# A change to a kernel

A Trainium2 kernel in raw Bass. Each change is traced through the code before it is run; then its result is given, and at the end why.

## The inputs

The reference program's inputs, by name, type and shape:

~~~text
L0_attn_x: float32 [4, 256, 256]
L0_attn_Wq: float32 [128, 256]
L0_attn_Wk: float32 [128, 256]
L0_attn_Wv: float32 [256, 256]
L0_attn_Wog: float32 [256, 256]
L0_attn_Wig: float32 [8, 256]
L0_attn_big: float32 [8]
L0_attn_Wfg: float32 [8, 256]
L0_attn_bfg: float32 [8]
L0_attn_gamma: float32 [8, 32]
L0_attn_Wout: float32 [256, 256]
L0_ffn_router_w: float32 [16, 256]
L0_ffn_expert_bias: float32 [16]
L0_ffn_gate_proj: float32 [16, 256, 224]
L0_ffn_up_proj: float32 [16, 256, 224]
L0_ffn_down_proj: float32 [16, 224, 256]
L1_attn_Wq: float32 [128, 256]
L1_attn_Wk: float32 [128, 256]
L1_attn_Wkg1: float32 [16, 256]
L1_attn_Wkg2: float32 [128, 16]
L1_attn_bkg2: float32 [128]
L1_attn_Wv: float32 [256, 256]
L1_attn_Wg: float32 [256, 256]
L1_attn_bg: float32 [256]
L1_attn_Wo: float32 [256, 256]
L1_ffn_gate_weight: float32 [32, 256]
L1_ffn_gate_up_proj: float32 [32, 192, 256]
L1_ffn_down_proj: float32 [32, 256, 96]
L1_ffn_layer_alpha: float32 []
~~~

## The kernel

This version passes the check below. Parts that the changes do not touch are left out, as marked.

~~~python
import itertools
from contextlib import ExitStack
import concourse.bass as bass
from concourse import mybir
ALU = mybir.AluOpType
ACT = mybir.ActivationFunctionType
F32 = mybir.dt.float32
# ... lines 8 to 16 stand in the diff
    NT = T // P
    KD = D // P
    TB = S // P
# ... lines 20 to 30 left out
    EPS_LN = 1e-5
    TAU = 0.05
    E0, I0 = a["gateup0"].shape[0], a["gateup0"].shape[2] // 2
# ... lines 34 to 39 left out
    with ExitStack() as ctx:
        def sb(name, shape, dt=F32):
            return ctx.enter_context(nc.sbuf_tensor(name, shape, dt))
        def sem(name):
            return ctx.enter_context(nc.semaphore(name))
# ... lines 45 to 50 stand in the diff
        zb = sb("zb", [P, BANK], BF16)
        head_masks = sb("head_masks", [P, 4])
        gate_b = sb("gate_b", [P, 2])
# ... lines 54 to 58 left out
        bg = sb("bg", [1, D])
        wkg2 = sb("wkg2", [16, P])
        iota_e = sb("iota_e", [P, E1])
        first8 = sb("first8", [P, 8])
        sums = sb("sums", [P, E0 + E1 + NH1])
        wr_sum = sums[:, 0:E0 + E1]
        head_sum = sums[:, E0 + E1:E0 + E1 + NH1]
# ... lines 66 to 71 stand in the diff
        XL = sb("XL", [P, KD, T], F32R)
        HTH, HTL = XH, XL
        OGATE = sb("OGATE", [P, NT, D])
# ... lines 75 to 78 left out
        FA_WORDS = KD * T + KD * W0C + VXC + DV0 + 2 * T + KD * D + 2 * BANK
        SQ = sb("SQ", [P, 4, D])
        FA = sb("FA", [P, FA_WORDS])
        at = 0
        def take(n):
            nonlocal at
            at += n
            return FA[:, at - n:at]
# ... lines 87 to 95 left out
        DEC = take(T)
        KT = take(T)
        STATE = take(2 * T).rearrange("p (s t) -> p s t", s=2)
# ... lines 99 to 104 stand in the diff
        W0H = RA[:, 0:KD * W0C].rearrange("p (k n) -> p k n", k=KD)
        W0L = RA[:, KD * W0C:2 * KD * W0C].rearrange("p (k n) -> p k n", k=KD)
        VTH = RA[:, 0:KD * T].rearrange("p (k t) -> p k t", k=KD)
        VTL = RA[:, KD * T:2 * KD * T].rearrange("p (k t) -> p k t", k=KD)
# ... lines 109 to 116 left out
        WRT = sb("WRT", [P, KD, E0 + E1])
        WRC = E0 + E1
# ... lines 119 to 124 stand in the diff
        NMH = sb("NMH", [P, S], F32R)
        NML = sb("NML", [P, S])
        NMD = sb("NMD", [P, 3 * P], F32R)
        BGH, BGL = NMH[0:1, 0:D], NMD[0:1, 0:D]
        ATF = sb("ATF", [P, 2, TB, P])
        EW = sb("EW", [P, 2, 3 * P])
        WW = sb("WW", [P, 3, 3 * P])
        st = sb("st", [P, NT, 6])
        mv = sb("mv", [P, NT, 2])
        rstd = sb("rstd", [P, NT])
        rv = sb("rv", [P, NT])
        nb = sb("nb", [P, NT])
# ... lines 137 to 143 left out
        EQ = sb("EQ", [P, NT, E1])
        rsum = sb("rsum", [P, NT])
# ... lines 146 to 151 stand in the diff
        t3 = sb("t3", [P, NT, 8])
        CW = sb("CW", [P, NT, E1])
        MG = KD * 2 * I0
        MD = 2 * D
        EG = sb("EG", [P, 2, MG])
        ED = sb("ED", [P, 2, MD])
        EGH = sb("EGH", [P, 2, MG], F32R)
        EGL = sb("EGL", [P, 2, MG], F32R)
        EDH = sb("EDH", [P, 2, MD], F32R)
        EDL = sb("EDL", [P, 2, MD], F32R)
        round_mark = sb("round_mark", [P, 3])
        SIL = sb("SIL", [P, 2, 256])
        WEIGHTS = [WW[:, 0, :], WW[:, 1, :], WW[:, 2, :], SIL[:].rearrange("p a c -> p (a c)")[:, 0:3 * P]]
        MI = 3 * P
        HH = SQ[:].rearrange("p a d -> p (a d)")[:, 0:2 * MI].rearrange("p (s c) -> p s c", s=2)
        EHH = sb("EHH", [P, 2, MI], F32R)
        EHL = sb("EHL", [P, 2, MI], F32R)
        ld_const = sem("ld_const")
# ... lines 170 to 177 left out
        ld_exp = [sem("ld_exp0"), sem("ld_exp1")]
# ... lines 179 to 185 left out
        pool_chain = sem("pool_chain")
# ... lines 187 to 197 left out
        w_split = sem("w_split")
# ... lines 199 to 222 left out
        tp_done = sem("tp_done")
        hi_done = sem("hi_done")
        lo_done = sem("lo_done")
        y_done = sem("y_done")
        ln_var = sem("ln_var")
        ln_rstd = sem("ln_rstd")
        ln_bias = sem("ln_bias")
        x_dve = sem("x_dve")
        x_act = sem("x_act")
# ... lines 232 to 236 left out
        exp_split = sem("exp_split")
# ... lines 238 to 243 left out
        dn_done = sem("dn_done")
# ... lines 245 to 258 left out
        s_done = sem("s_done")
        qs_done = sem("qs_done")
# ... lines 261 to 266 stand in the diff
            def link(self, ins):
                ins.then_inc(self.s, 1)
                self.n += 1
                self.eng.wait_ge(self.s, self.n)
            def mark(self, ins):
                ins.then_inc(self.s, 1)
                self.n += 1
                return self.n
            def need(self, n):
                self.eng.wait_ge(self.s, n)
# ... lines 277 to 281 left out
        def wait_x(eng, n, t):
            eng.wait_ge(x_act if t // 2 % 2 else x_dve, n * (NT // 2) + 2 * (t // 4) + t % 2 + 1)
        class Moe:
# ... lines 285 to 297 left out
            def buffers(self, par):
                flat = lambda x: x[:].rearrange("p a c -> p (a c)")
                if self.parts == 1:
                    g = [x[:, par, 0:self.gcols] for x in (EG, EGH, EGL)]
                    d = [x[0:self.IP, par, 0:self.dcols] for x in (ED, EDH, EDL)]
                elif par == 0:
                    g = [flat(x)[:, 0:self.gcols] for x in (EG, EGH, EGL)]
                    d = [flat(x)[:, 0:self.dcols] for x in (ED, EDH, EDL)]
                else:
                    n = self.gcols
                    g = [FA[:, 0:n], RA[:, 0:n], RA[:, n:2 * n]]
                    d = [FA[:, GLA_WORDS:GLA_WORDS + self.dcols], RA[:, 2 * n:2 * n + self.dcols],
# ... lines 310 to 317 stand in the diff
        def run_units(eng, m, now, later, between=None):
            base = UB[m.n]
            def step(pos, u, have_past):
                for j in range(max(m.parts, len(later))):
# ... lines 322 to 333 left out
            with eng.Fori(1, m.total // m.body) as i:
                for pos in range(m.body):
                    step(pos, i * m.body + (base + pos), True)
            for pos in range(max(lag for _, lag in later)):
# ... lines 338 to 343 stand in the diff
        HEADS_AT, SQUARE_AT, SUMS_AT = (4, 5), (5, 6), (6, 7)
        HEAD_ORDER = (0, 3, 1, 2, 4, 7, 5, 6)
        block = ctx.enter_context(nc.Block())
        @block.sync
        def _(sp):
            sp.dma_start(XT, a["xT"].rearrange("(k p) t -> p k t", p=P)).then_inc(ld_xt, 16)
            sp.dma_start(W0T, a["w0T"].rearrange("(k p) n -> p k n", p=P)).then_inc(ld_w0, 16)
            consts = [(ident[:], a["ident"]), (identb[:], a["identb"]), (futb[:], a["futb"]),
# ... lines 352 to 358 stand in the diff
            sp.dma_start(WRT[:], a["wrT"].rearrange("(k p) n -> p k n", p=P)).then_inc(ld_wr, 16)
# ... lines 360 to 365 stand in the diff
                gate_up, src = (a["gateup0"], a["down0"]) if m.n == 0 else (a["gateup1"], a["down1"])
                land_g, _, _, land_d, _, _ = m.buffers(par)
                sp.dma_start(land_g.rearrange("p (k c) -> p k c", k=KD),
                             gate_up[bass.ds(e, 1)].rearrange("o (k p) i -> p (o k) i", p=P)
                             ).then_inc(ld_exp[par], 16)
                sp.dma_start(land_d.rearrange("p (c d) -> p c d", d=D),
                             src[bass.ds(e, 1)].rearrange("o (c p) d -> p (o c) d", p=m.IP)
                             ).then_inc(ld_exp[par], 16)
# ... lines 374 to 386 left out
        def _(pool):
# ... lines 388 to 390 left out
            def split(hi, lo, src):
                ch.link(pool.tensor_scalar(hi, src, 1.0, 0.0, ALU.mult, ALU.add))
                return pool.tensor_tensor(lo, src, hi.bitcast(F32), ALU.subtract)
            pool.wait_ge(ld_w0, 16)
            pool.tensor_scalar(W0H[:, :, Q0:Q0 + 2 * P], W0T[:, :, Q0:Q0 + 2 * P], 1.0, 0.0, ALU.mult, ALU.add
                               ).then_inc(w0_hi, 1)
# ... lines 397 to 403 stand in the diff
            split(WO0H[:], WO0L[:], WO0T).then_inc(w_split, 1)
            pool.wait_ge(ld_wr, 16)
            split(WRS[:, :, 0:WRC], WRS[:, :, WRC:2 * WRC], WRT[:]).then_inc(w_split, 1)
            pool.wait_ge(v_centred, 2)
            split(W1H[:], W1L[:], W1T).then_inc(w_split, 1)
            pool.wait_ge(ld_wo1, 16)
            split(WO1H[:], WO1L[:], WO1T).then_inc(w_split, 1)
# ... lines 411 to 413 left out
            def split_expert(m, par, loaded, free_at, ordinal):
                pool.wait_ge(ld_exp[par], loaded)
                if free_at is not None:
                    pool.wait_ge(dn_done, free_at)
                pool.tensor_tensor(round_mark[:, 0:1], round_mark[:, 1:2], round_mark[:, 2:3], ALU.add)
                g, gh, gl, d, dh, dl = m.buffers(par)
                pool.tensor_scalar(gh, g, 1.0, 0.0, ALU.mult, ALU.add).then_inc(pool_chain, 1)
                pool.tensor_scalar(dh, d, 1.0, 0.0, ALU.mult, ALU.add).then_inc(pool_chain, 1)
                pool.wait_ge(pool_chain, ordinal * 2 + (chained + 2))
                pool.tensor_tensor(gl, g, gh.bitcast(F32), ALU.subtract)
                pool.tensor_tensor(dl, d, dh.bitcast(F32), ALU.subtract
                                   ).then_inc(exp_split, 1)
            split(BGH, BGL, bg[:]).then_inc(w_split, 1)
            chained = ch.n
            loads = 16 * 2
# ... lines 429 to 440 stand in the diff
                if v >= 2:
                    pool.wait_ge(qs_used, v - 1)
                c = slice(BANK if v == DV1 - 1 else 0, T)
                pool.tensor_tensor(QS[:, v % 2, c], STATE[:, v % 2, c], QT[:, c], ALU.mult).then_inc(qs_done, 1)
# ... lines 445 to 450 left out
        def _(act):
            ch = Counter(act, act_chain)
            warmed = itertools.count()
            def warm(func):
                c = next(warmed)
                act.activation(act_scratch[:, c:c + 1], ident[:, 0:1], func)
# ... lines 457 to 483 left out
            for u in range((B + 1) * NH0):
                b, h = u // NH0, u % NH0
                if b < B:
# ... lines 487 to 491 left out
                    act.activation(EW[:, u % 2, S:S + P], bank(u % 2)[:, S:S + P], ACT.Exp,
                                   bias=ATF[:, 0, 1, c:c + 1]).then_inc(e_ready, 1)
# ... lines 494 to 500 left out
            def head_rstd(n, nh):
                warm(ACT.Sqrt)
                act.wait_ge(var_ready, n + 1)
                act.activation(hr[:, :, 0:nh], hr[:, :, 0:nh], ACT.Sqrt).then_inc(rstd_ready, 1)
            def hi_parts(n, dst):
                for p in range(NT // 2):
                    act.wait_ge(tp_done, n * (NT // 2) + p + 1)
                    act.activation(dst[:, :, p * 2 * P:(p + 1) * 2 * P].rearrange("p k (t c) -> p t k c", t=2),
# ... lines 509 to 517 stand in the diff
                                       bias=nb[:, t:t + 1], scale=rstd[:, t:t + 1]).then_inc(x_act, 1)
                warm(ACT.Exp)
            def evacuate_logits(n):
                act.wait_ge(rt_mm, 3 * n + 1)
                act.activation(LT[:, 0:BANK], bank(0)[0:2 * WRC, :], ACT.Copy).then_inc(lt_read, 1)
            def router_exp(n, E):
                act.wait_ge(rt_max, n + 1)
                act.activation(PR[:, :, 0:E], LG[:, :, 0:E], ACT.Exp).then_inc(rt_exp, 1)
                warm(ACT.Silu)
            def moe_act(m):
                IP, I = m.IP, m.I
                def silu(pos, u, j):
                    s, q = (pos * m.parts + j) % 2, m.part(u, j)
                    act.wait_ge(gu_done, q + 1)
                    wait_past(act, h_ready, q - 1)
                    act.activation(SIL[:, s, 0:I], bank(s)[:, 0:I], ACT.Silu).then_inc(sil_done, 1)
                def hi(pos, u):
                    s = pos % 2
                    act.wait_ge(ht_done, u + 1)
# ... lines 537 to 551 stand in the diff
            def value_hi(k, b0):
                for hf in range(2):
                    act.wait_ge(vt_mm, 2 * k + hf + 1)
                    act.activation(VTH[:, k, hf * BANK:(hf + 1) * BANK], bank(b0 + hf), ACT.Copy).then_inc(vt_hi, 1)
# ... lines 556 to 590 left out
            moe_act(MOES[1])
            layernorm(3, XA)
        @block.vector
# ... lines 594 to 599 stand in the diff
            def weights_lo(c0, cn):
                dve.tensor_tensor(W0L[:, :, c0:c0 + cn], W0T[:, :, c0:c0 + cn],
                                  W0H[:, :, c0:c0 + cn].bitcast(F32), ALU.subtract).then_inc(x0_split, 1)
            dve.wait_ge(w0_hi, 1)
            weights_lo(Q0, 2 * P)
            def centre_values(view, nh):
# ... lines 606 to 608 left out
                ch.link(ins)
                ch.link(dve.tensor_scalar(acc, acc, -1.0 / (D // nh), None, ALU.mult))
                for k in range(KD):
# ... lines 612 to 618 stand in the diff
            dve.wait_ge(w0_hi, 2)
            weights_lo(O0, D)
            dve.wait_ge(w0v_hi, 1)
# ... lines 622 to 696 left out
            def lo_parts(n, dst, hi):
                for p in range(NT // 2):
                    dve.wait_ge(hi_done, n * (NT // 2) + p + 1)
                    ap = lambda x: x[:, :, p * 2 * P:(p + 1) * 2 * P].rearrange("p k (t c) -> p t k c", t=2)
                    for t in range(2):
                        ins = dve.tensor_tensor(ap(dst)[:, t], bank(p).rearrange("p (t k c) -> p t k c", t=2, k=KD)[:, t],
                                                ap(hi).bitcast(F32)[:, t], ALU.subtract)
                    ins.then_inc(lo_done, 1)
            def layernorm(n, dst, y, count):
                for p in range(NT // 2):
                    dve.wait_ge(y, count(p))
                    for t in (2 * p, 2 * p + 1):
                        stats = ch.mark(dve.bn_stats(st[:, t, :], bank(4 + p)[:, (t % 2) * D:(t % 2 + 1) * D]))
                ch.need(stats)
                for t in range(NT):
                    ins = dve.bn_aggr(mv[:, t, :], st[:, t, :])
# ... lines 713 to 719 stand in the diff
                    if t // 2 % 2 == 0:
                        dve.tensor_scalar(dst[:, t, :], bank(4 + t // 2)[:, (t % 2) * D:(t % 2 + 1) * D],
                                          mv[:, t, 0:1], rstd[:, t:t + 1], ALU.subtract, ALU.mult).then_inc(x_dve, 1)
# ... lines 723 to 768 left out
            def combine(m, i):
# ... lines 770 to 781 left out
                if i % 3 == 0:
                    ins = dve.tensor_tensor(eq, iota_e[:, e0:e1].unsqueeze(1).unsqueeze(3).broadcast_to(shape),
                                            each(tif[:]), ALU.is_equal)
                elif i % 3 == 1:
                    ins = dve.tensor_tensor(eq, eq, each(t2[:]), ALU.mult)
# ... lines 787 to 790 left out
            def moe_dve(m):
                I, IP = m.I, m.IP
                W = I // m.pair
                def gate_up(pos, u, part):
# ... lines 795 to 799 left out
                    for j in range(m.pair):
# ... lines 801 to 807 left out
                        ins = dve.scalar_tensor_tensor(
# ... lines 809 to 811 left out
                def lo(pos, u):
                    s = pos % 2
                    dve.wait_ge(hhi_done, u + 1)
                    c = slice(0, m.IC * P)
                    dve.tensor_tensor(EHL[0:IP, s, c], bank(2 + s)[0:IP, c], EHH[0:IP, s, c].bitcast(F32),
# ... lines 817 to 836 stand in the diff
                                  ALU.add).then_inc(g_read, 1)
            halves = [slice(hf * BANK, (hf + 1) * BANK) for hf in range(2)]
# ... lines 839 to 883 left out
            for p in range(NT // 2):
                dve.wait_ge(o_mm, p + 1)
                o = bank(p).rearrange("p (t v h) -> p t h v", t=2, v=DV1)
                for t in range(2):
                    ins = dve.tensor_tensor(OGATE[:, 2 * p + t, :].rearrange("p (h v) -> p h v", h=NH1), o[:, t],
# ... lines 889 to 904 left out
        def _(pe):
            def mm3(o, lhs, rhs, start, stop):
                n = 3 * len(lhs)
                i = 0
                for (lh, ll), (rh, rl) in zip(lhs, rhs):
                    for l, r in ((lh, rh), (lh, rl), (ll, rh)):
                        ins = pe.matmul(o, l, r, start=start and i == 0, stop=stop and i == n - 1,
                                        skip_group_check=True)
                        i += 1
                return ins
            def xs(t):
                return [(XH[:, k, t * P:(t + 1) * P], XL[:, k, t * P:(t + 1) * P]) for k in range(KD)]
            def xm(hf):
                return [(XH[:, k, hf * BANK:(hf + 1) * BANK], XL[:, k, hf * BANK:(hf + 1) * BANK]) for k in range(KD)]
            def ws(wh, wl, c, n):
                return [(wh[:, k, c:c + n], wl[:, k, c:c + n]) for k in range(KD)]
# ... lines 921 to 934 left out
            for g, c in ((2, Q0), (4, K0)):
                for hf in range(2):
                    mm3(bank(g + hf), ws(W0H, W0L, c, P), xm(hf), True, True).then_inc(qk_mm, 1)
            pe.wait_ge(x0_split, 3)
            for t in range(NT):
                if t >= 2:
                    pe.wait_ge(vo_done, t - 1)
                mm3(bank(6 + t % 2), xs(t), ws(W0H, W0L, 0, 2 * D), True, True).then_inc(vo_mm, 1)
            def gates_to_tokens(src, dst):
# ... lines 944 to 950 stand in the diff
            def decays(u):
                r = bank(u % 2)
# ... lines 953 to 958 left out
                pe.matmul(own, identb[:], futb[:].unsqueeze(1).broadcast_to([P, 2, P]), start=False, stop=True,
                          skip_group_check=True).then_inc(r_ready, 1)
            def scores(p):
# ... lines 962 to 964 left out
                for tt, c0 in enumerate((0, S)):
                    for u in (2 * p, 2 * p + 1):
                        h = HEAD_ORDER[u % NH0]
                        rows = slice(32 * (h // 2), 32 * (h // 2) + 32)
# ... lines 969 to 1052 left out
            def moe_pe(m):
# ... lines 1054 to 1057 left out
                def gate_up(pos, u, j):
                    s, par = (pos * m.parts + j) % 2, pos // m.units
                    if pos % m.units == 0 and j == 0:
                        first = (u - (base + pos)) // m.units if not isinstance(u, int) else 0
                        pe.wait_ge(exp_split, first + (EB[m.n] + par + 1))
                    wait_past(pe, h_ready, m.part(u, j) - 1)
                    wh, wl = [x.rearrange("p (k c) -> p k c", k=KD)[:, :, j * 2 * I:(j + 1) * 2 * I]
                              for x in m.buffers(par)[1:3]]
                    ins = mm3(bank(s)[:, 0:2 * I], xs(pos % m.units), ws(wh, wl, 0, 2 * I), True, True)
                    ins.then_inc(gu_done, 1)
                def turn(pos, u):
                    s = pos % 2
                    pe.wait_ge(h_ready, m.part(u, m.parts - 1) + 1)
                    wait_past(pe, hlo_done, u - 1)
                    for j in range(IC):
                        ins = pe.transpose(bank(2 + s)[0:IP, j * P:(j + 1) * P], HH[:, s, j * IP:(j + 1) * IP], ident[:])
                    ins.then_inc(ht_done, 1)
                def down(pos, u):
                    s, par = pos % 2, pos // m.units
                    pe.wait_ge(hlo_done, u + 1)
                    t = pos % m.units
                    lhs = [(EHH[0:IP, s, c * P:(c + 1) * P], EHL[0:IP, s, c * P:(c + 1) * P]) for c in range(IC)]
                    dh, dl = m.buffers(par)[4:6]
                    rhs = [(dh[:, c * D:(c + 1) * D], dl[:, c * D:(c + 1) * D]) for c in range(IC)]
                    ins = mm3(bank(4 + t // 2)[:, (t % 2) * D:(t % 2 + 1) * D], lhs, rhs, False, True)
# ... lines 1083 to 1088 stand in the diff
            transposes(0, HC, lambda t: pe.wait_ge(gated, t + 1))
            pe.wait_ge(w_split, 1)
            project(0, WO0H, WO0L)
# ... lines 1092 to 1098 stand in the diff
                for hf in range(2):
                    if after is not None:
                        pe.wait_ge(*after(hf))
                    mm3(bank(b0 + hf), ws(W1H, W1L, c, P), xm(hf), True, True).then_inc(done, 1)
            feature_major(4, Z1, g_mm, lambda hf: (lo_done, 2 * (NT // 2) + 2 * (hf + 1)))
            for hf in range(2):
                mm3(bank(hf), ws(W1H, W1L, V1, P), xm(hf), True, True).then_inc(vt_mm, 1)
# ... lines 1106 to 1197 left out
def kernel(**inputs):
# ... lines 1199 to 1202 left out
    B, S, D = g["L0_attn_x"].shape
    P = 128
# ... lines 1205 to 1208 left out
    rows = np.arange(P)
# ... lines 1210 to 1223 left out
    bf = ml_dtypes.bfloat16
    futb = np.where(rows[:, None] > rows[None, :], -1e30, 0.0).astype(bf)
    block2 = np.zeros((P, 2, 2 * NH1), f32)
    for i in range(2):
        block2[rows, i, i * NH1 + rows // DK1] = 1
    sums = np.concatenate([np.tile(np.eye(48, dtype=f32), (3, 1))[0:P],
                           np.tile(np.eye(NH1, dtype=f32), (P // NH1, 1))], 1)
# ... lines 1231 to 1233 left out
    arrays = {
# ... lines 1235 to 1239 left out
        "w1T": np.concatenate([wv1, g["L1_attn_Wg"], g["L1_attn_Wq"], g["L1_attn_Wk"],
                               np.tile(g["L1_attn_Wkg1"], (8, 1))]).T,
        "wo1T": g["L1_attn_Wo"].T,
        "wrT": np.concatenate([g["L0_ffn_router_w"], g["L1_ffn_gate_weight"]]).T,
        "gate_b": np.stack([np.tile(g["L0_attn_big"], P // NH0), np.tile(g["L0_attn_bfg"], P // NH0)], 1),
# ... lines 1245 to 1259 left out
        "rep1": rep1,
        "iota_e": rowsof(np.arange(32, dtype=f32)),
# ... lines 1262 to 1267 stand in the diff
    for name, v in arrays.items():
        v = np.ascontiguousarray(v)
# ... lines 1270 to 1275 left out
~~~

## The check

Each version is built for the chip and then run in the instruction-level simulator with its race detector on. The run must end, and the outputs must be finite and agree with the reference within bounds. A version can fail by a data race, a semaphore race, a deadlock, NaN or inf, wrong values, a read of memory that it has not written, or a refusal by the build. The simulator fills memory that was never written with NaN and refuses most reads of bytes that still belong to an earlier tile.

## Change 1, to the kernel above

~~~diff
--- before.py
+++ after.py
@@ -8,9 +8,11 @@
 F32R = mybir.dt.float32r
 BF16 = mybir.dt.bfloat16
 U32 = mybir.dt.uint32
+I32 = mybir.dt.int32
 AX_X = mybir.AxisListType.X
 P = 128
 BANK = 512
+NCONST = 18
 def build_kernel(nc, a, out):
     B, S, D = a["x"].shape
     T = B * S
@@ -45,6 +47,11 @@
         PS = ctx.enter_context(nc.psum_tensor("PS", [P, 8, BANK], F32))
         def bank(n):
             return PS[:, n, :]
+        TOP0 = 4
+        SLOT_TILES = (T * TOP0 - E0) // P + E0
+        TABLE = 48
+        xg = nc.dram_tensor("xg", (SLOT_TILES * P, D), F32).ap()
+        yg = nc.dram_tensor("yg", (SLOT_TILES * P, D), F32).ap()
         ident = sb("ident", [P, P])
         identb = sb("identb", [P, P], BF16)
         futb = sb("futb", [P, P], BF16)
@@ -66,6 +73,12 @@
         block2 = sb("block2", [P, 2, 2 * NH1])
         sel0 = sb("sel0", [P, B * NH0], F32R)
         rep1 = sb("rep1", [P, 8, P], F32R)
+        earlier = sb("earlier", [P, P], BF16)
+        tile_no = sb("tile_no", [1, TABLE])
+        signs = sb("signs", [1, E0])
+        chosen, onesb = zb[:, 0:NT * E0], zb[:, NT * E0:NT * E0 + P]
+        tile_needs, tile_par, tiles_to = [bg[:, c:c + n].bitcast(I32)
+                                          for c, n in ((0, TABLE), (TABLE, TABLE), (2 * TABLE, E0))]
         XA = sb("XA", [P, NT, D])
         XB = sb("XB", [P, NT, D])
         XH = sb("XH", [P, KD, T], F32R)
@@ -99,6 +112,13 @@
         QS = take(2 * T).rearrange("p (s t) -> p s t", s=2)
         OT = take(KD * T).rearrange("p (k t) -> p k t", k=KD)
         GLA_WORDS = at
+        picks = FA[:, 0:NT * E0 * TOP0].rearrange("p (t e k) -> p t e k", t=NT, e=E0)
+        picks2 = FA[:, NT * E0 * TOP0:2 * NT * E0 * TOP0].rearrange("p (t e k) -> p t e k", t=NT, e=E0)
+        passed = FA[0:1, 1024:1024 + TABLE * E0].rearrange("p (i e) -> p i e", i=TABLE)
+        tile_no_f = FA[0:1, 1024 + TABLE * E0:1024 + TABLE * E0 + TABLE]
+        XG = FA[:, 2048:3072].rearrange("p (s d) -> p s d", s=4)
+        YO = FA[:, 3072:4096].rearrange("p (s d) -> p s d", s=4)
+        GT = FA[:, 4096:4096 + 20 * D].rearrange("p (s d) -> p s d", s=20)
         OSQ = [SQ[:].rearrange("p a d -> p (a d)"), QS[:, 0, :]]
         KG, KGL = OT[:, 0, :], OT[:, 1, :]
         RA = sb("RA", [P, max(2 * KD * W0C, 2 * KD * T)], F32R)
@@ -119,6 +139,8 @@
         WRS = sb("WRS", [P, KD, 2 * WRC], F32R)
         GI = sb("GI", [P, S])
         GF = sb("GF", [P, S])
+        slots_f = GI[:, 0:NT * TOP0]
+        etiles, elast, efirst = [GI[:, NT * TOP0 + n * E0:NT * TOP0 + (n + 1) * E0] for n in range(3)]
         NL = sb("NL", [P, S])
         AS = sb("AS", [P, S])
         MX = sb("MX", [P, S])
@@ -146,6 +168,7 @@
         rbest = sb("rbest", [P, NT])
         top = sb("top", [P, NT, 8])
         tix = sb("tix", [P, NT, 8], U32)
+        slots = tix[:].rearrange("p t k -> p (t k)")[:, 0:NT * TOP0]
         tif = sb("tif", [P, NT, 8])
         t1 = sb("t1", [P, NT, 8])
         t2 = sb("t2", [P, NT, 8])
@@ -261,6 +284,28 @@
         qs_last = sem("qs_last")
         o_mm = sem("o_mm")
         qs_used = sem("qs_used")
+        zero_set = sem("zero_set")
+        xg_zero = sem("xg_zero")
+        mask_ready = sem("mask_ready")
+        rank_mm = sem("rank_mm")
+        slots_ready = sem("slots_ready")
+        tables_ready = sem("tables_ready")
+        scattered = sem("scattered")
+        xg_ld = [sem(f"xg_ld{i}") for i in range(4)]
+        yg_st = [sem(f"yg_st{i}") for i in range(4)]
+        back_ld = [sem(f"back_ld{i}") for i in range(5)]
+        sx_tp = sem("sx_tp")
+        sx_hi = sem("sx_hi")
+        sx_lo = sem("sx_lo")
+        sgu_done = sem("sgu_done")
+        ssil_done = sem("ssil_done")
+        sh_ready = sem("sh_ready")
+        sht_done = sem("sht_done")
+        shh_done = sem("shh_done")
+        shl_done = sem("shl_done")
+        tiles_done = sem("tiles_done")
+        y_evac = sem("y_evac")
+        back_used = sem("back_used")
         class Counter:
             def __init__(self, eng, s):
                 self.eng, self.s, self.n = eng, s, 0
@@ -310,8 +355,8 @@
                          flat(W1H)[:, 0:self.dcols]]
                 return g + d
         MOES = [Moe(0, E0, I0, 1, 1, 2, 4), Moe(1, E1, I1, PAIR, QUAD // PAIR, 3, 8)]
-        UB = [0, MOES[0].total, MOES[0].total + MOES[1].total]
-        UP = [0, MOES[0].total * MOES[0].parts]
+        UB = [0, 0, MOES[1].total]
+        UP = [0, 0]
         EB = [0, MOES[0].E, MOES[0].E + MOES[1].E]
         xd = a["x"].rearrange("b (n p) d -> p (b n) d", p=P)
         outd = out.rearrange("b (n p) d -> p (b n) d", p=P)
@@ -338,6 +383,7 @@
                 for fn, lag in later:
                     if pos < lag:
                         fn((pos - lag) % m.body, base + m.total + pos - lag)
+        LN_BASE = (0, 1, 1 + NT // 2, 2 + NT // 2)
         SQUARES_AT = 12
         LATE_VALUES_AT = 1
         FLOOR_AT, EVAC_AT, TOKENS_AT = 2, 1, 4
@@ -352,7 +398,8 @@
                       (head_masks[:], a["head_masks"]), (gate_b[:], a["gate_b"]), (gamma[:], a["gamma"]),
                       (bias_r0[:], a["bias_r0"]), (alpha[:], a["alpha"]), (bkg[:], a["bkg"]), (bg[:], a["bg"]),
                       (wkg2[:], a["wkg2T"]), (iota_e[:], a["iota_e"]), (first8[:], a["first8"]),
-                      (block2[:], a["block2"]), (sums[:], a["sums"])]
+                      (block2[:], a["block2"]), (sums[:], a["sums"]), (earlier[:], a["earlier"]),
+                      (tile_no[:], a["tile_no"]), (signs[:], a["signs"])]
             for dst, src in consts:
                 sp.dma_start(dst, src).then_inc(ld_const, 16)
             sp.dma_start(WO0T, a["wo0T"].rearrange("(k p) n -> p k n", p=P)).then_inc(ld_wo0, 16)
@@ -360,6 +407,10 @@
             sp.dma_start(W1T, a["w1T"].rearrange("(k p) n -> p k n", p=P)).then_inc(ld_w1, 16)
             sp.dma_start(WO1T, a["wo1T"].rearrange("(k p) n -> p k n", p=P)).then_inc(ld_wo1, 16)
             sp.dma_start(XA[:], xd).then_inc(ld_x, 16)
+            sp.wait_ge(zero_set, 1)
+            sp.dma_start(xg.rearrange("(n p) d -> p n d", p=P),
+                         EQ[:].rearrange("p t e -> p (t e)").unsqueeze(1).broadcast_to([P, SLOT_TILES, D])
+                         ).then_inc(xg_zero, 16)
             def load_expert(m, e, par, free_at):
                 if free_at is not None:
                     sp.wait_ge(exp_split, free_at)
@@ -397,7 +448,7 @@
             pool.tensor_scalar(W0H[:, :, O0:O0 + D], W0T[:, :, O0:O0 + D], 1.0, 0.0, ALU.mult, ALU.add
                                ).then_inc(w0_hi, 1)
             ch.link(pool.memset(round_mark[:], 0.0))
-            pool.wait_ge(ld_const, 16 * 15)
+            pool.wait_ge(ld_const, 16 * NCONST)
             pool.wait_ge(ld_wo0, 16)
             for k in range(KD):
                 ch.link(pool.tensor_scalar(WO0T[:, k, :], WO0T[:, k, :], gamma[:, k:k + 1], 0.0, ALU.mult, ALU.add))
@@ -429,12 +480,41 @@
             m = MOES[0]
             for e in range(2):
                 split_expert(m, e % 2, loads, None, e)
-            with pool.Fori(1, m.E // 2) as i:
-                for par in range(2):
-                    split_expert(m, par, i * loads + loads, i * m.body + (par + 1) * m.units - m.body, i * 2 + par)
+            pool.wait_ge(xg_zero, 16)
+            pool.wait_ge(slots_ready, 1)
+            for t in range(NT):
+                wait_x(pool, 0, t)
+                for k in range(TOP0):
+                    n = t * TOP0 + k
+                    pool.indirect_dma_start(
+                        out=xg, out_offset=bass.IndirectOffsetOnAxis(ap=slots[:, n:n + 1], axis=0),
+                        in_=XB[:, t, :], in_offset=None).then_inc(scattered, 16)
+            pool.wait_ge(tables_ready, 1)
+            for e in range(2, m.E):
+                free_at = pool.value_load(tiles_to[0:1, e - 2:e - 1], min_val=1, max_val=SLOT_TILES + 1)
+                pool.wait_ge(ld_exp[e % 2], loads * (e // 2 + 1))
+                pool.wait_ge(tiles_done, free_at)
+                pool.tensor_tensor(round_mark[:, 0:1], round_mark[:, 1:2], round_mark[:, 2:3], ALU.add)
+                g, gh, gl, d, dh, dl = m.buffers(e % 2)
+                pool.tensor_scalar(gh, g, 1.0, 0.0, ALU.mult, ALU.add).then_inc(pool_chain, 1)
+                pool.tensor_scalar(dh, d, 1.0, 0.0, ALU.mult, ALU.add).then_inc(pool_chain, 1)
+                pool.wait_ge(pool_chain, chained + 2 * (e + 1))
+                pool.tensor_tensor(gl, g, gh.bitcast(F32), ALU.subtract)
+                pool.tensor_tensor(dl, d, dh.bitcast(F32), ALU.subtract).then_inc(exp_split, 1)
+            for r in range(4):
+                pool.wait_ge(yg_st[r], 16 * len(range(r, SLOT_TILES, 4)))
+            for t in range(NT):
+                if t >= 5:
+                    pool.wait_ge(back_used, t - 4)
+                for k in range(TOP0):
+                    n = t * TOP0 + k
+                    pool.indirect_dma_start(
+                        out=GT[:, n % 20, :], out_offset=None, in_=yg,
+                        in_offset=bass.IndirectOffsetOnAxis(ap=slots[:, n:n + 1], axis=0)).then_inc(back_ld[t % 5], 16)
             m = MOES[1]
             had = loads * (EB[1] // 2)
-            split_expert(m, 0, had + loads, UB[1], EB[1])
+            pool.wait_ge(tiles_done, 1 + SLOT_TILES)
+            split_expert(m, 0, had + loads, None, EB[1])
             pool.wait_ge(q_ready, 4)
             for v in range(DV1):
                 pool.wait_ge(s_done, v + 1)
@@ -509,9 +589,9 @@
                                    bank(p).rearrange("p (t k c) -> p t k c", t=2, k=KD), ACT.Copy).then_inc(hi_done, 1)
             def layernorm(n, dst):
                 warm(ACT.Sqrt)
-                act.wait_ge(ln_var, n + 1)
+                act.wait_ge(ln_var, LN_BASE[n] + 1)
                 act.activation(rstd[:], rv[:], ACT.Sqrt).then_inc(ln_rstd, 1)
-                act.wait_ge(ln_bias, n + 1)
+                act.wait_ge(ln_bias, LN_BASE[n] + 1)
                 for t in range(NT):
                     if t // 2 % 2:
                         act.activation(dst[:, t, :], bank(4 + t // 2)[:, (t % 2) * D:(t % 2 + 1) * D], ACT.Identity,
@@ -537,15 +617,72 @@
                     wait_past(act, dn_done, u - 1)
                     act.activation(EHH[0:IP, s, 0:m.IC * P], bank(2 + s)[0:IP, 0:m.IC * P], ACT.Copy).then_inc(hhi_done, 1)
                 run_units(act, m, silu, [(hi, 1)])
+            def load_tile(i):
+                act.dma_start(XG[:, i % 4, :], xg[i * P:(i + 1) * P, :]).then_inc(xg_ld[i % 4], 16)
+            def store_tile(i):
+                act.wait_ge(y_evac, i + 1)
+                act.dma_start(yg[i * P:(i + 1) * P, :], YO[:, i % 4, :]).then_inc(yg_st[i % 4], 16)
+            def sparse_act():
+                I, IP, IC, N = MOES[0].I, MOES[0].IP, MOES[0].IC, SLOT_TILES
+                def tokens_hi(i):
+                    act.wait_ge(sx_tp, i + 1)
+                    c = slice((i % 8) * P, (i % 8 + 1) * P)
+                    act.activation(XH[:, :, c], bank(2 + i % 2)[:, 0:D].rearrange("p (k c) -> p k c", k=KD), ACT.Copy
+                                   ).then_inc(sx_hi, 1)
+                act.wait_ge(scattered, 16 * NT * TOP0)
+                for i in range(3):
+                    load_tile(i)
+                tokens_hi(0)
+                for i in range(N + 3):
+                    if i + 1 < N:
+                        tokens_hi(i + 1)
+                    if i + 3 < N:
+                        if i >= 1:
+                            act.wait_ge(sx_tp, i)
+                        load_tile(i + 3)
+                    if i < N:
+                        act.wait_ge(sgu_done, i + 1)
+                        if i >= 2:
+                            act.wait_ge(sh_ready, i - 1)
+                        act.activation(SIL[:, i % 2, 0:I], bank(i % 2)[:, 0:I], ACT.Silu).then_inc(ssil_done, 1)
+                    if 0 <= i - 1 < N:
+                        v = i - 1
+                        act.wait_ge(sht_done, v + 1)
+                        if v >= 2:
+                            act.wait_ge(tiles_done, v)
+                        act.activation(EHH[0:IP, v % 2, 0:IC * P], bank(4 + v % 2)[0:IP, 0:IC * P], ACT.Copy
+                                       ).then_inc(shh_done, 1)
+                    if 0 <= i - 3 < N:
+                        store_tile(i - 3)
+                    if 0 <= i - 2 < N:
+                        v = i - 2
+                        act.wait_ge(tiles_done, v + 2)
+                        if v >= 4:
+                            act.wait_ge(yg_st[v % 4], 16 * (v // 4))
+                        act.activation(YO[:, v % 4, :], bank(6 + v % 2)[:, 0:D], ACT.Copy).then_inc(y_evac, 1)
+            def layernorm_pairs(dst, hi):
+                warm(ACT.Sqrt)
+                for p in range(NT // 2):
+                    two = slice(2 * p, 2 * p + 2)
+                    act.wait_ge(ln_var, 1 + p + 1)
+                    act.activation(rstd[:, two], rv[:, two], ACT.Sqrt).then_inc(ln_rstd, 1)
+                    if p % 2:
+                        act.wait_ge(ln_bias, 1 + p + 1)
+                        for t in (2 * p, 2 * p + 1):
+                            act.activation(dst[:, t, :], XB[:, t, :], ACT.Identity, bias=nb[:, t:t + 1],
+                                           scale=rstd[:, t:t + 1]).then_inc(x_act, 1)
+                    act.wait_ge(tp_done, 2 * (NT // 2) + p + 1)
+                    act.activation(hi[:, :, p * 2 * P:(p + 1) * 2 * P].rearrange("p k (t c) -> p t k c", t=2),
+                                   bank(p).rearrange("p (t k c) -> p t k c", t=2, k=KD), ACT.Copy).then_inc(hi_done, 1)
+                warm(ACT.Exp)
             head_rstd(0, NH0)
             hi_parts(0, HTH)
             layernorm(0, XB)
             hi_parts(1, XH)
             evacuate_logits(0)
             router_exp(0, E0)
-            moe_act(MOES[0])
-            layernorm(1, XA)
-            hi_parts(2, XH)
+            sparse_act()
+            layernorm_pairs(XA, XH)
             for hf in range(2):
                 act.wait_ge(g_mm, hf + 1)
                 act.activation(KGL[0:16, hf * BANK:(hf + 1) * BANK], bank(4 + hf)[0:16, :], ACT.Copy).then_inc(z_ready, 1)
@@ -594,6 +731,7 @@
         def _(dve):
             ch = Counter(dve, dve_chain)
             dve.memset(zb[:], 0.0).then_inc(zb_set, 1)
+            dve.memset(EQ[:], 0.0).then_inc(zero_set, 1)
             for k in range(KD):
                 dve.wait_ge(xt_hi, k + 1)
                 dve.tensor_tensor(XL[:, k, :], XT[:, k, :], XH[:, k, :].bitcast(F32), ALU.subtract)
@@ -612,7 +750,7 @@
                     ins = dve.tensor_tensor(view(k), view(k), col(hn[:, k, 0:nh], D // nh), ALU.add)
                 return ins
             centre_values(lambda k: W0T[:, k, V0:V0 + D].rearrange("p (h v) -> p h v", h=NH0), NH0).then_inc(v_centred, 1)
-            dve.wait_ge(ld_const, 16 * 15)
+            dve.wait_ge(ld_const, 16 * NCONST)
             dve.tensor_scalar(gate_bs[:], gate_b[:], 1.0 / CAP, None, ALU.mult).then_inc(gate_bias, 1)
             dve.memset(VX[:, :, :, DV0:DV0 + 1], 1.0)
             dve.memset(VXF[:, VXC:VXC + DV0], 1.0).then_inc(ones_set, 1)
@@ -713,7 +851,7 @@
                 ch.link(ins)
                 ch.link(dve.tensor_scalar(rv[:], mv[:, :, 1], EPS_LN, None, ALU.add))
                 dve.reciprocal(rv[:], rv[:]).then_inc(ln_var, 1)
-                dve.wait_ge(ln_rstd, n + 1)
+                dve.wait_ge(ln_rstd, LN_BASE[n] + 1)
                 dve.scalar_tensor_tensor(out=nb[:], in0=mv[:, :, 0], scalar=-1.0, in1=rstd[:], op0=ALU.mult,
                                          op1=ALU.mult).then_inc(ln_bias, 1)
                 for t in range(NT):
@@ -817,20 +955,106 @@
                                       ALU.subtract).then_inc(hlo_done, 1)
                 run_units(dve, m, gate_up, [(lo, 1)], lambda slot: combine(m, 3 + slot))
                 ch.need(combined[0])
+            def dispatch():
+                te = "p (t e) -> p t e"
+                dve.memset(onesb, 1.0)
+                ch.link(dve.tensor_tensor(picks, iota_e[:, 0:E0].unsqueeze(1).unsqueeze(3).broadcast_to([P, NT, E0, TOP0]),
+                                          tif[:, :, 0:TOP0].unsqueeze(2).broadcast_to([P, NT, E0, TOP0]), ALU.is_equal))
+                with nc.allow_low_precision(reason="the sums are zero or one"):
+                    dve.tensor_reduce(chosen.rearrange(te, t=NT), picks, AX_X, ALU.add).then_inc(mask_ready, 1)
+                dve.wait_ge(rank_mm, 1)
+                ranks = bank(3)[:, 0:NT * E0].rearrange(te, t=NT)
+                counts = bank(3)[:, NT * E0:(NT + 1) * E0]
+                big = float(1 << 23)
+                ch.link(dve.tensor_scalar(etiles, counts, 63.25, 1.0 / P, ALU.add, ALU.mult))
+                ch.link(dve.tensor_scalar(etiles, etiles, big, None, ALU.add))
+                ch.link(dve.tensor_scalar(etiles, etiles, -big, None, ALU.add))
+                ch.link(dve.tensor_tensor_scan(elast, etiles, etiles, 0.0, ALU.add, ALU.max))
+                ch.link(dve.tensor_tensor(efirst, elast, etiles, ALU.subtract))
+                rk = CW[:].rearrange("p t e -> p (t e)")[:, 0:NT * E0].rearrange(te, t=NT)
+                ch.link(dve.scalar_tensor_tensor(out=rk, in0=efirst.unsqueeze(1).broadcast_to([P, NT, E0]),
+                                                 scalar=float(P), in1=ranks, op0=ALU.mult, op1=ALU.add))
+                ch.link(dve.tensor_tensor(picks2, picks, rk.unsqueeze(3).broadcast_to([P, NT, E0, TOP0]), ALU.mult))
+                ch.link(dve.tensor_reduce(slots_f.rearrange("p (t k) -> p t k", t=NT),
+                                          picks2.rearrange("p t e k -> p t k e"), AX_X, ALU.add))
+                dve.tensor_copy(slots, slots_f).then_inc(slots_ready, 1)
+                shape = [1, TABLE, E0]
+                dve.wait_ge(w_split, 5)
+                ch.link(dve.tensor_tensor(passed, elast[0:1, :].unsqueeze(1).broadcast_to(shape),
+                                          tile_no[:].unsqueeze(2).broadcast_to(shape), ALU.is_le))
+                ch.link(dve.tensor_reduce(tile_no_f, passed, AX_X, ALU.add))
+                ch.link(dve.tensor_scalar(tile_needs, tile_no_f, E0 - 1.0, 1.0, ALU.min, ALU.add))
+                ch.link(dve.tensor_tensor(passed, passed, signs[:].unsqueeze(1).broadcast_to(shape), ALU.mult))
+                ch.link(dve.tensor_reduce(tile_no_f, passed, AX_X, ALU.add))
+                ch.link(dve.tensor_copy(tile_par, tile_no_f))
+                dve.tensor_scalar(tiles_to, elast[0:1, :], 1.0, None, ALU.add).then_inc(tables_ready, 1)
+            def sparse_dve():
+                I, IP, IC, N = MOES[0].I, MOES[0].IP, MOES[0].IC, SLOT_TILES
+                def tokens_lo(i):
+                    dve.wait_ge(sx_hi, i + 1)
+                    c = slice((i % 8) * P, (i % 8 + 1) * P)
+                    dve.tensor_tensor(XL[:, :, c], bank(2 + i % 2)[:, 0:D].rearrange("p (k c) -> p k c", k=KD),
+                                      XH[:, :, c].bitcast(F32), ALU.subtract).then_inc(sx_lo, 1)
+                tokens_lo(0)
+                for i in range(N + 1):
+                    if i + 1 < N:
+                        tokens_lo(i + 1)
+                    if i < N:
+                        dve.wait_ge(ssil_done, i + 1)
+                        if i >= 2:
+                            dve.wait_ge(sht_done, i - 1)
+                        dve.tensor_tensor(HH[:, i % 2, 0:I], SIL[:, i % 2, 0:I], bank(i % 2)[:, I:2 * I], ALU.mult
+                                          ).then_inc(sh_ready, 1)
+                    if i >= 1:
+                        v = i - 1
+                        dve.wait_ge(shh_done, v + 1)
+                        dve.tensor_tensor(EHL[0:IP, v % 2, 0:IC * P], bank(4 + v % 2)[0:IP, 0:IC * P],
+                                          EHH[0:IP, v % 2, 0:IC * P].bitcast(F32), ALU.subtract).then_inc(shl_done, 1)
+            def combine_tokens(dst, lo, hi):
+                for p in range(NT // 2):
+                    two = slice(2 * p, 2 * p + 2)
+                    for t in (2 * p, 2 * p + 1):
+                        dve.wait_ge(back_ld[t % 5], 16 * TOP0 * (t // 5 + 1))
+                        for k in range(TOP0):
+                            ins = dve.scalar_tensor_tensor(out=XB[:, t, :], in0=GT[:, (t * TOP0 + k) % 20, :],
+                                                           scalar=t2[:, t, k:k + 1], in1=XB[:, t, :], op0=ALU.mult,
+                                                           op1=ALU.add)
+                            if k == TOP0 - 1:
+                                ins.then_inc(back_used, 1)
+                            else:
+                                ch.link(ins)
+                        dve.wait_ge(back_used, t + 1)
+                        stats = ch.mark(dve.bn_stats(st[:, t, :], XB[:, t, :]))
+                    ch.need(stats)
+                    for t in (2 * p, 2 * p + 1):
+                        ins = dve.bn_aggr(mv[:, t, :], st[:, t, :])
+                    ch.link(ins)
+                    ch.link(dve.tensor_scalar(rv[:, two], mv[:, two, 1], EPS_LN, None, ALU.add))
+                    dve.reciprocal(rv[:, two], rv[:, two]).then_inc(ln_var, 1)
+                    dve.wait_ge(ln_rstd, 1 + p + 1)
+                    dve.scalar_tensor_tensor(out=nb[:, two], in0=mv[:, two, 0], scalar=-1.0, in1=rstd[:, two],
+                                             op0=ALU.mult, op1=ALU.mult).then_inc(ln_bias, 1)
+                    if p % 2 == 0:
+                        for t in (2 * p, 2 * p + 1):
+                            dve.tensor_scalar(dst[:, t, :], XB[:, t, :], mv[:, t, 0:1], rstd[:, t:t + 1], ALU.subtract,
+                                              ALU.mult).then_inc(x_dve, 1)
+                    dve.wait_ge(hi_done, 2 * (NT // 2) + p + 1)
+                    ap = lambda x: x[:, :, p * 2 * P:(p + 1) * 2 * P].rearrange("p k (t c) -> p t k c", t=2)
+                    for t in range(2):
+                        ins = dve.tensor_tensor(ap(lo)[:, t], bank(p).rearrange("p (t k c) -> p t k c", t=2, k=KD)[:, t],
+                                                ap(hi).bitcast(F32)[:, t], ALU.subtract)
+                    ins.then_inc(lo_done, 1)
             apply_rstd(0, NH0)
             lo_parts(0, HTL, HTH)
             dve.wait_ge(w_split, 3)
             layernorm(0, XB, y_done, lambda p: 2 * p + 2)
             lo_parts(1, XL, XH)
             softmax(0, E0, bias_r0[:])
+            dispatch()
             normalise(t2, top, 4, None).then_inc(weights_ready, 1)
             dve.wait_ge(weights_ready, 1)
-            for i in range(3):
-                combine(MOES[0], i)
-            ch.need(combined[0])
-            moe_dve(MOES[0])
-            layernorm(1, XA, dn_done, lambda p: UB[1] - NT + 2 * p + 2)
-            lo_parts(2, XL, XH)
+            sparse_dve()
+            combine_tokens(XA, XL, XH)
             for hf in range(2):
                 dve.wait_ge(g_mm, 3 + hf)
                 dve.tensor_scalar(KG[:, hf * BANK:(hf + 1) * BANK], bank(6 + hf), bkg[:, 0:1], None,
@@ -944,7 +1168,7 @@
                 for tt in range(TB):
                     ins = pe.transpose(dst[:, tt * P:(tt + 1) * P], src[:, tt * P:(tt + 1) * P], ident[:])
                 ins.then_inc(gt_mm, 1)
-            pe.wait_ge(ld_const, 16 * 15)
+            pe.wait_ge(ld_const, 16 * NCONST)
             pe.wait_ge(k_ready, 2)
             pe.wait_ge(nm_ready, 2)
             gates_to_tokens(AS, bank(4))
@@ -1083,6 +1307,63 @@
                     ins.then_inc(dn_done, 1)
                 run_units(pe, m, gate_up, [(turn, 1), (down, 2)])
                 pe.wait_ge(dn_done, base + m.total)
+            def ranks():
+                pe.wait_ge(mask_ready, 1)
+                pe.matmul(bank(3)[:, 0:NT * E0], earlier[:], chosen, start=True, stop=False, skip_group_check=True
+                          ).then_inc(tiles_done, 1)
+                for t in range(NT):
+                    out = bank(3)[:, (t + 1) * E0:(NT + 1) * E0].rearrange("p (n e) -> p n e", e=E0)
+                    ins = pe.matmul(out, onesb, chosen[:, t * E0:(t + 1) * E0].unsqueeze(1).broadcast_to([P, NT - t, E0]),
+                                    start=False, stop=(t == NT - 1), skip_group_check=True)
+                ins.then_inc(rank_mm, 1)
+            def sparse_pe():
+                m, N = MOES[0], SLOT_TILES
+                I, IP, IC = m.I, m.IP, m.IC
+                def take(i):
+                    pe.wait_ge(xg_ld[i % 4], 16 * (i // 4 + 1))
+                    if i >= 2:
+                        pe.wait_ge(sx_lo, i - 1)
+                    for k in range(KD):
+                        ins = pe.transpose(bank(2 + i % 2)[:, k * P:(k + 1) * P], XG[:, i % 4, k * P:(k + 1) * P], ident[:])
+                    ins.then_inc(sx_tp, 1)
+                pars = {}
+                def gate_up(i):
+                    pars[i] = pe.value_load(tile_par[0:1, i:i + 1], min_val=0, max_val=1)
+                    needs = pe.value_load(tile_needs[0:1, i:i + 1], min_val=1, max_val=m.E)
+                    pe.wait_ge(exp_split, needs)
+                    pe.wait_ge(sx_lo, i + 1)
+                    if i >= 2:
+                        pe.wait_ge(sh_ready, i - 1)
+                    wh, wl = [x[:, bass.ds(pars[i], 1), 0:m.gcols].rearrange("p o (k c) -> p (o k) c", k=KD)
+                              for x in (EGH, EGL)]
+                    mm3(bank(i % 2)[:, 0:2 * I], xs(i % 8), ws(wh, wl, 0, 2 * I), True, True).then_inc(sgu_done, 1)
+                def turn(i):
+                    pe.wait_ge(sh_ready, i + 1)
+                    if i >= 2:
+                        pe.wait_ge(shl_done, i - 1)
+                    for j in range(IC):
+                        ins = pe.transpose(bank(4 + i % 2)[0:IP, j * P:(j + 1) * P], HH[:, i % 2, j * IP:(j + 1) * IP], ident[:])
+                    ins.then_inc(sht_done, 1)
+                def down(i):
+                    pe.wait_ge(shl_done, i + 1)
+                    if i >= 2:
+                        pe.wait_ge(y_evac, i - 1)
+                    lhs = [(EHH[0:IP, i % 2, c * P:(c + 1) * P], EHL[0:IP, i % 2, c * P:(c + 1) * P]) for c in range(IC)]
+                    dh, dl = [x[0:IP, bass.ds(pars[i], 1), 0:m.dcols].rearrange("p o (c d) -> p (o c) d", c=IC)
+                              for x in (EDH, EDL)]
+                    mm3(bank(6 + i % 2)[:, 0:D], lhs, [(dh[:, c, :], dl[:, c, :]) for c in range(IC)], True, True
+                        ).then_inc(tiles_done, 1)
+                pe.wait_ge(tables_ready, 1)
+                take(0)
+                for i in range(N + 2):
+                    if i + 1 < N:
+                        take(i + 1)
+                    if i < N:
+                        gate_up(i)
+                    if 0 <= i - 1 < N:
+                        turn(i - 1)
+                    if 0 <= i - 2 < N:
+                        down(i - 2)
             pe.wait_ge(hc_ready, NT)
             pe.wait_ge(ld_x, 16)
             residual(XA)
@@ -1092,7 +1373,8 @@
             transposes(1, XB, lambda t: wait_x(pe, 0, t))
             pe.wait_ge(w_split, 2)
             router(0, 1, 0, E0)
-            moe_pe(MOES[0])
+            ranks()
+            sparse_pe()
             transposes(2, XA, lambda t: wait_x(pe, 1, t))
             pe.wait_ge(w_split, 4)
             def feature_major(b0, c, done, after=None):
@@ -1262,6 +1544,9 @@
         "first8": rowsof(np.arange(8, 0, -1).astype(f32)),
         "block2": block2,
         "sums": sums,
+        "earlier": (rows[:, None] < rows[None, :]).astype(bf),
+        "tile_no": np.arange(48, dtype=f32)[None],
+        "signs": np.where(np.arange(16) % 2 == 0, 1, -1).astype(f32)[None],
     }
     nc = bacc.Bacc("TRN2", target_bir_lowering=False, num_devices=1)
     feeds, aps = {}, {}
~~~

### Trace

1. Hunks in order.
- I32, NCONST=18; DRAM `xg`, `yg`; SBUF `earlier`, `tile_no`, `signs`.
- Aliases: `chosen`/`onesb` on zb, three tables on bg, picks/XG/YO/GT on FA, slots_f and etiles on GI, slots on tix.
- New semaphores; UB, UP and LN_BASE rebased.
- SP: three constants and the zero fill of xg. Pool: scatter, register-gated expert splits, gather.
- ACT: `sparse_act`, `layernorm_pairs`. DVE: `dispatch`, `sparse_dve`, `combine_tokens`. PE: `ranks`, `sparse_pe`.
- Host: three new arrays.

2. Shapes. `xs(i % 8)`, 16 signs and 32 iota entries give NT=8, T=1024, E0=16, E1=32; D=256, KD=2. SLOT_TILES=(4096-16)//128+16=31+16=47, within TABLE=48. EQ is 8*32=256 words, equal to D, so the zero source matches. The bg tables end at 48+48+16=112 of 256. Constants went 15 to 18, and all three waits use NCONST.

3. Does the zero fill race? `dve.memset(EQ[:], 0.0).then_inc(zero_set, 1)` precedes SP's wait; Pool waits xg_zero 16 before scattering. EQ is next visibly written by layer 1's `combine`, which follows the gather and hence xg_zero. Whether softmax touches EQ is left out.

4. Rank arithmetic. `earlier[k,m]` is k<m, giving exclusive ranks in columns 0:128 of bank 3. The first matmul starts the bank; tile t adds its totals to groups t+1..8, so column group 8 (128:144) is counts, overwritten first because its bits are clear. The PSUM page's accumulate rule in the Trainium skill supports that. Ceiling: count 0 gives 63.25/128=0.494 to 0; 1 gives 0.502 to 1; 128 gives 1.494 to 1; 129 gives 1.502 to 2. The scan accumulates nonnegative values, so the max is harmless. Slots are efirst*128+rank, distinct and below 6016. Only one input of that instruction is PSUM.

5. Are same-engine reads safe in `dispatch`? Each intermediate goes through `ch.link`. onesb's memset precedes the reduce that increments mask_ready on a FIFO engine. bg is overwritten only after `dve.wait_ge(w_split, 5)`: WO0, WR, W1, WO1 and bg make five, so Pool has read it. tif previously sat behind weights_ready before use; whether softmax links it is in omitted lines. tix is rewritten only after the linked picks. FA 0:1840 is disjoint from XG 2048:3072, YO 3072:4096 and GT 4096:9216.

6. Semaphore bases. `ranks` adds one to tiles_done, then down(i) makes it i+2. ACT's EHH reuse waits v, meaning down(v-2); evacuation waits v+2, meaning down(v)... down(v) gives exactly v+2, correct. Pool's tiles_to=elast+1 means every tile of that expert is down. pool_chain for e=2 waits chained+6, and layer 1's ordinal 16 waits chained+34: consistent. Layer 1 waits tiles_done 48 before overwriting flat EGH.

7. Pipeline. Trip 0: take(0), take(1), gate_up(0) with sx_lo 1. Trip 10: take(11) needs sx_lo 10; gate_up(10) needs sx_lo 11 from DVE's trip 9; turn(9) needs sh_ready 10; down(8) needs shl_done 9 and y_evac 7. ACT's trip 10 evacuates tile 8 at tiles_done 10, after down(8). Last: down(46) in trip 48, evacuated in ACT trip 48, stored in trip 49 (N+3=50 trips). Banks 2/3 wait for lo; take(1) into bank 3 follows tables_ready, set after the DVE reads. Banks 4–7 were drained, since `wait_x` gates transposes(1).

8. Can the register waits form a cycle? gate_up(i) for the first tile of expert n waits exp_split n+1; Pool's split of n waits for all tiles of n-2. In a trip, gate_up(i) precedes down(i-2). If expert n-1 has two tiles, the last tile of n-2 is i-3, already down in trip i-1: progress. If n-1 has one tile, it is i-2, whose down follows the blocked gate_up: a hang. With zero tiles it is worse. So any expert 1 to 14 with at most 128 tokens hangs. The mean is 4096/16=256, about two or three tiles; the routing data and bias_r0 are not printed. This is a genuine data-dependent exposure.

9. Parity table: n passed experts give alternating sum n%2, the parity of expert n. Past the end n=16 gives parity 0 with needs 16: old finite weights on unused rows, never gathered.

10. DMA buffers. xg_ld[i%4] has one load in flight; load(i+3) waits sx_tp i, freeing slot (i-1)%4. scattered waits the full 16*32=512. yg_st waits 16*(v//4), which includes store v-4. Gather slot n%20 is reused after back_used t-4; back_ld waits the full 64 per turn. The DMA page of the Trainium skill says that only a complete count proves landing; each wait here is complete.

11. `layernorm_pairs`. ln_var reaches 5 after four pairs, matching LN_BASE[2]=5. Pair 0 raises x_dve to 6; PE waits 5 and 6, transposes, and ACT waits tp_done 9, DVE hi_done 9. Pair 1 uses x_act after ln_bias 3. No cycle. XB updates are linked and wait on back_ld, which transitively follows all scatter reads.

12. Layer 1 with UB[1]=0: its unit semaphores are no longer raised by layer 0, since all sparse work uses new ones; dn_done starts at zero too. EB still counts 16 exp_split increments. Later users of zb, if any, are omitted.

13. Forecast: printed waits close the buffer reuse and counts. The riskiest new access is Pool's overwrite of EGH for expert e, closed by `pool.wait_ge(tiles_done, free_at)`. The leading danger is the hang of step 8, needing an expert at half the mean load; balanced routing avoids it. A pass is the likelier result.

Verdict before the run: it passes the check (chance of passing: 64 in 100).

### Result

The version deadlocked.

~~~text
DeadlockException: Deadlock detected!
simulate(): machine quiescent with 10 timeline(s) still parked — deadlock:
  Core 0: PE waits for PL, PL waits for PE.
  The program has branches, so an instruction said to be still to come may never run.
  Core 0: PE is stuck at I-7206 (EventSemaphore, just before kernel.py:1135): exp_split (Sem169) is 12 and must be >= 13. PL I-534 (TensorTensor, kernel.py:503) would add 1, but comes 4 instructions after I-529, where PL is stuck; 7 more instructions would add to it.
  Core 0: PL is stuck at I-529 (TensorTensor, kernel.py:497): tiles_done (Sem225) is 30 and must be >= 31. PE I-7256 (Matmult, kernel.py:1135) would add 1, but comes 24 instructions after I-7206, where PE is stuck; 17 more instructions would add to it.
  Core 0: DVE is stuck at I-2954 (EventSemaphore, just before kernel.py:1006): ssil_done (Sem220) is 31 and must be >= 32. ACT I-1485 (Activation, kernel.py:647) would add 1, but comes 1 instruction after I-1484, where ACT is stuck; 15 more instructions would add to it.
  Core 0: SP is stuck at I-9983 (FusedRegOps, just before kernel.py:419): exp_split (Sem169) is 12 and must be >= 13. PL
~~~

## Trying a fix

Step 8 found it: PE's `exp_split` 12 of 13 blocks `gate_up(31)`, expert 12's first tile. PL needs `tiles_done` 31, from `down(29)`, later in that trip; expert 11 has only tile 30. DVE's `ssil_done` 31 follows; SP's line is cut. Empty experts need a tile too.

~~~diff
--- before.py
+++ after.py
@@ -969,5 +969,5 @@
                 ch.link(dve.tensor_scalar(etiles, counts, 63.25, 1.0 / P, ALU.add, ALU.mult))
                 ch.link(dve.tensor_scalar(etiles, etiles, big, None, ALU.add))
-                ch.link(dve.tensor_scalar(etiles, etiles, -big, None, ALU.add))
+                ch.link(dve.tensor_scalar(etiles, etiles, -big, 1.0, ALU.add, ALU.max))
                 ch.link(dve.tensor_tensor_scan(elast, etiles, etiles, 0.0, ALU.add, ALU.max))
                 ch.link(dve.tensor_tensor(efirst, elast, etiles, ALU.subtract))
@@ -1359,10 +1359,10 @@
                     if i + 1 < N:
                         take(i + 1)
+                    if 0 <= i - 2 < N:
+                        down(i - 2)
                     if i < N:
                         gate_up(i)
                     if 0 <= i - 1 < N:
                         turn(i - 1)
-                    if 0 <= i - 2 < N:
-                        down(i - 2)
             pe.wait_ge(hc_ready, NT)
             pe.wait_ge(ld_x, 16)
~~~

`down(i - 2)` now precedes `gate_up(i)`; its `shl_done` and `y_evac` counts come from ACT and DVE work that needs no later gate_up. The floor of one tile puts the last tile of expert n-2 at i-2 or earlier. With z empty experts the total is at most 16 + (4080 + z)//128, still 47 for z below 16. Waits and final counts stay. The risk is a fault hidden behind the deadlock, in the gather or layer 1, whose FA guards are partly left out. Chance of passing: 77 in 100.

The patched version passed the check.

The run confirms that the cycle is gone for this routing; the patched version was not run on a chip. The patch cures the fault. An empty expert now takes up a tile. The clamp was not run alone, and no printed result shows that an expert was empty. The gather and layer 1 gave no fault.

## Why change 1 failed

A tile that waits for a rewritten weight slot must not stand in PE's order ahead of the `down` that frees the slot. Before the change the wait was on `i * m.body + (par + 1) * m.units - m.body`: every expert ran `m.units` units, and `down` lags by two. Routed tiles can shrink that distance to one tile or none, while the lag stays at two.

A chip would hang: the debugging page of the Trainium skill names unsatisfiable semaphore waits as a cause.

The trace in hindsight. Step 8 reached the exact cycle and its condition: an expert with one tile, "whose down follows the blocked gate_up". Step 13 then discounted it: "balanced routing avoids it". That balance was assumed from the mean of 256 tokens, with nothing printed that enforces it. The printed code pointed the other way: `SLOT_TILES = (T * TOP0 - E0) // P + E0` reserves tiles for uneven routing, and `etiles` allowed 0 or 1 tile. Step 8's "any expert 1 to 14" is slightly too wide: if every earlier expert is empty, `free_at` is 1 and `ranks` alone meets it.

Step 13 also offered `pool.wait_ge(tiles_done, free_at)` as the closing line of the riskiest access. It does order that overwrite, and the patched version keeps it, yet it was one half of the cycle. Step 7's middle trip listed sx_lo, sh_ready, shl_done and y_evac but left out the `exp_split` wait of `gate_up(10)`.

The tiles_done offsets in step 6 and the rounding in step 4 hold.

To carry over. Where a software pipeline waits on a double-buffered weight slot freed by its own later stage, run it with the smallest group (one item, then none) between two users of the slot. A hang found for an allowed group size should be weighed against what the code enforces, not against the average load.
